# A change to a kernel

A Trainium2 kernel in Tile. Each change is traced through the code before it is run; then its result is given, and at the end why.

## The inputs

From the reference program:

~~~python
kernel_name = 'mk_xattn_ffn_d2_seqx_r4_8e1316'
~~~

The reference program's inputs, by name, type and shape:

~~~text
x: float32 [16, 112, 256]
ctx_1024: float32 [16, 375, 256]
mask_1x1xSxS2_ff0: float32 [1, 1, 112, 375]
mask_BxS_bk1: bool [16, 112]
L0_xattn_wq: float32 [256, 256]
L0_xattn_wk: float32 [256, 256]
L0_xattn_wv: float32 [256, 256]
L0_xattn_wo: float32 [256, 256]
L0_ffn_wr: float32 [8, 256]
L0_ffn_w1: float32 [8, 256, 1024]
L0_ffn_b1: float32 [8, 1024]
L0_ffn_w2: float32 [8, 1024, 256]
L0_ffn_b2: float32 [8, 256]
L1_ffn_gate_w: float32 [256, 8]
L1_ffn_w1: float32 [8, 256, 1024]
L1_ffn_w2: float32 [8, 1024, 256]
L1_ffn_w3: float32 [8, 256, 1024]
~~~

## The kernel

This version passes the check below. Parts that the changes do not touch are left out, as marked.

~~~python
from contextlib import ExitStack
import concourse.bass as bass
import concourse.tile as tile
from concourse import mybir
from concourse.masks import make_identity
from concourse._compat import with_exitstack
F32 = mybir.dt.float32
I32 = mybir.dt.int32
U32 = mybir.dt.uint32
U8 = mybir.dt.uint8
AF = mybir.ActivationFunctionType
ALU = mybir.AluOpType
AX = mybir.AxisListType
PSUM = bass.MemoryType.PSUM
DRAM = bass.MemoryType.DRAM
B, S, S2, D = 16, 112, 375, 256
H, HD = 16, 16
E, F = 8, 1024
KC = D // 128
FC = F // 128
NK, KT = 3, 125
T = B * S
TOP_K = 2
CAP = max(8, int(max(1, T * TOP_K // E) * 1.25))
NJ = CAP // S
ROWS = E * CAP
FULL = T
# ... lines 28 to 34 stand in the diff
JITTER2 = 0.02
assert CAP == NJ * S and S2 == NK * KT and CAP1 == 5 * ST and (FULL - CAP1) % (3 * ST) == 0
@with_exitstack
def xattn_ffn_kernel(ctx: ExitStack, tc: tile.TileContext, a: dict, out: bass.AP):
    nc = tc.nc
    const = ctx.enter_context(tc.tile_pool(name="const", bufs=1))
    dram = ctx.enter_context(tc.tile_pool(name="dram", bufs=1, space=DRAM))
    wpool = ctx.enter_context(tc.tile_pool(name="wpool", bufs=2))
    small = ctx.enter_context(tc.tile_pool(name="small", bufs=2))
    ident = const.tile([128, 128], F32, name="ident")
    make_identity(nc, ident)
    ones = const.tile([S, S], F32, name="ones")
    nc.gpsimd.memset(ones, 1.0)
    before = const.tile([S, S], F32, name="before")
    nc.gpsimd.affine_select(
        out=before, in_=ones, pattern=[[1, S]], compare_op=ALU.is_gt, fill=0.0, base=0, channel_multiplier=-1
    )
    iota8 = const.tile([S, E], F32, name="iota8")
    nc.gpsimd.iota(iota8, pattern=[[1, E]], base=0, channel_multiplier=0, allow_small_or_imprecise_dtypes=True)
    spare = const.tile([S, 1], F32, name="spare")
# ... lines 55 to 66 stand in the diff
    bias1 = const.tile([S, B], F32, name="bias1")
    wrT = const.tile([128, KC, E], F32, name="wrT")
    gw = const.tile([128, KC, E], F32, name="gw")
    b1T = const.tile([128, E, FC], F32, name="b1T")
    mults = const.tile([S, B, TOP_K], F32, name="mults")
    dest1 = const.tile([S, B, TOP_K], I32, name="dest1")
    macc1 = const.tile([S, B + 1, E], F32, name="macc1")
    nc.gpsimd.memset(macc1[:, 0, :], 0.0)
    most = const.tile([1, 1], I32, name="most")
    def w_in(src, e, name, pool=wpool):
        t = pool.tile([128, KC, F], F32, tag="w", name=f"{name}_{e}")
        nc.sync.dma_start(out=t, in_=src[e].rearrange("(k p) f -> p k f", p=128))
        return t
    def w_out(src, e, name, pool=wpool):
# ... lines 81 to 86 stand in the diff
        nc.vector.bn_aggr(out=mv[:, j, :], in_=st)
# ... lines 88 to 94 stand in the diff
        for _ in range(3):
            nc.gpsimd.tensor_tensor(t, r, r, ALU.mult)
            nc.gpsimd.tensor_tensor(t, t, v, ALU.mult)
            nc.gpsimd.tensor_scalar(t, t, -0.5, 1.5, ALU.mult, ALU.add)
# ... lines 99 to 106 stand in the diff
        for k in range(KC):
# ... lines 108 to 121 stand in the diff
            iota8.unsqueeze(1).unsqueeze(1).to_broadcast(full),
            num.unsqueeze(3).to_broadcast(full),
            ALU.is_equal,
# ... lines 125 to 131 stand in the diff
        return m
    def places(psum, tag, acc, t0, oh, m, n):
# ... lines 134 to 142 stand in the diff
    def scatter(name, slots, rows, src):
        inst = nc.gpsimd.indirect_dma_start(
            out=slots[:, :], out_offset=bass.IndirectOffsetOnAxis(ap=rows, axis=0), in_=src, in_offset=None
        ).ins
        if scattered[name]:
            tc.declare_no_dep(inst, group=name, reason="other rows")
# ... lines 149 to 159 stand in the diff
    c_T = [cpool.tile([128, KC, S2], F32, name=f"cT_{b}") for b in range(B)]
    with tc.tile_pool(name="aw", bufs=1) as aw, tc.tile_pool(name="ap", bufs=2) as ap, tc.tile_pool(
        name="ps_sc", bufs=4, space=PSUM
    ) as ps_sc, tc.tile_pool(name="ps_t", bufs=3, space=PSUM) as ps_t, tc.tile_pool(
        name="ps_av", bufs=1, space=PSUM
    ) as ps_av:
        wq = aw.tile([128, KC, D], F32, name="wq")
        wk = aw.tile([128, KC, D], F32, name="wk")
        wv = aw.tile([128, KC, D], F32, name="wv")
        wo = aw.tile([128, KC, D], F32, name="wo")
# ... lines 170 to 176 stand in the diff
            nc.sync.dma_start(out=c_nat[b], in_=a["ctx_1024"][b].rearrange("(c p) d -> p c d", p=KT))
        def load_x(b0, n):
            nc.sync.dma_start(out=x[:, b0 : b0 + n, :], in_=a["x"][b0 : b0 + n].rearrange("b s d -> s b d"))
        def load_w(q, t, n):
            q.dma_start(out=t, in_=a[f"L0_xattn_{n}"].rearrange("(k p) f -> p k f", p=128))
        load_c(0)
        load_w(nc.scalar, wk, "wk")
        load_x(0, 2)
        load_w(nc.scalar, wq, "wq")
        load_w(nc.sync, wv, "wv")
        nc.sync.dma_start(out=nmask, in_=a["mask_1x1xSxS2_ff0"][0, 0])
# ... lines 188 to 197 left out
        load_c(3)
        nc.sync.dma_start(out=wr_nat, in_=a["L0_ffn_wr"])
        nc.sync.dma_start(out=gw, in_=a["L1_ffn_gate_w"].rearrange("(k p) e -> p k e", p=128))
        nc.sync.dma_start(out=b1_nat, in_=a["L0_ffn_b1"].rearrange("e (k p) -> (e k) p", p=128))
        load_c(4)
        nc.sync.dma_start(out=mrow, in_=a["mask_BxS_bk1"])
        load_c(5)
        load_x(8, 4)
        for b in range(6, B):
            load_c(b)
# ... lines 208 to 217 stand in the diff
                nc.sync.dma_start(
                    out=slots[e * FULL : (e + 1) * FULL, :].rearrange("(p r) d -> p r d", p=128),
                    in_=zeros.unsqueeze(1).to_broadcast([128, FULL // 128, D]),
                )
        for v in vs:
            nc.gpsimd.memset(v, 1.0)
        band = ap.tile([128, 2, 4, HD], F32, tag="raw", name="band", bufs=1)
        nc.vector.tensor_copy(band, ident.rearrange("q (i p d) -> q p i d", i=4, p=2))
# ... lines 226 to 232 stand in the diff
            return ps_t.tile([128, 512], F32, tag="t", name=name)
        def context_T(b):
            for k in range(KC):
                ps = bank("ps_c")
                for c in range(NK):
                    nc.tensor.transpose(
                        ps[:, c * KT : (c + 1) * KT], c_nat[b][:, c, k * 128 : (k + 1) * 128], ident[:KT, :KT]
                    )
                if k:
                    nc.vector.tensor_copy(c_T[b][:, k, :], ps[:, :S2])
                else:
                    nc.scalar.copy(c_T[b][:, k, :], ps[:, :S2])
        def key_T(b, c):
            if c == 0:
                kTs[b] = ap.tile([128, KC, S2], F32, tag="kT", name="kT")
            ps = bank("ps_k")
            for k in range(KC):
                nc.tensor.matmul(
                    ps[:, :S2], wk[:, k, c * 128 : (c + 1) * 128], c_T[b][:, k, :], start=(k == 0), stop=(k == KC - 1)
                )
            nc.scalar.copy(kTs[b][:, c, :], ps[:, :S2])
# ... lines 254 to 268 left out
        def layer_norm1(g):
            mv = small.tile([S, QB, 2], F32, tag="mv1", name="mv1")
# ... lines 271 to 273 left out
        def normed1(g):
            mv, rstd = xn1[g]
# ... lines 276 to 285 left out
        def query_T(g):
            xnT = qTs[g]
            qT = qTs[g] = ap.tile([128, 2, KC, QB * S], F32, tag="qT", name="qT")
# ... lines 289 to 297 left out
            nc.vector.tensor_scalar(qT[:, 1], src, par[:, 1:2], None, ALU.mult)
        def queries_first(b):
            raw = raws.pop(b)
            ps = bank("ps_r")
            for n in range(NG):
                nc.tensor.transpose(ps[:S, n * 128 : (n + 1) * 128], raw[:, n, :], ident)
            src = ps[:S, :].rearrange("s (n i w) -> s n i w", n=NG, i=4)
            rs = small.tile([S, NG, 4, 1], F32, tag="rs", name="rs")
            nc.vector.reciprocal(rs, src[:, :, :, HD : HD + 1])
            o = ap.tile([S, NG, 4, HD], F32, tag="o", name="o", bufs=1)
            nc.vector.tensor_tensor(o, src[:, :, :, 0:HD], rs.to_broadcast([S, NG, 4, HD]), ALU.mult)
            raws[b] = o
        def heads_first(b):
            o = raws.pop(b).rearrange("s n i d -> s (n i d)")
            oTs[b] = ap.tile([128, KC, S], F32, tag="oT", name="oT", bufs=1)
            ps = bank("ps_u")
            for k in range(KC):
                nc.tensor.transpose(ps[:, k * S : (k + 1) * S], o[:, k * 128 : (k + 1) * 128], ident[:S, :S])
            nc.scalar.copy(oTs[b], ps[:, : KC * S].rearrange("p (k s) -> p k s", k=KC))
        def output(b):
            oT = oTs.pop(b)
            ps = bank("ps_o")
# ... lines 320 to 325 stand in the diff
        def normed2(b):
            mv, rstd = xn2[b]
            xn2[b] = normed(ap, mv, rstd, 0, x[:, b, :], "xn2", 6)
        def routing_T(b):
            xTs[b] = ap.tile([128, KC, S], F32, tag="xT", name="xT", bufs=1)
            ps = bank("ps_xT")
            for k in range(KC):
                nc.tensor.transpose(ps[:, k * S : (k + 1) * S], xn2[b][:, k * 128 : (k + 1) * 128], ident[:S, :S])
            nc.scalar.copy(xTs[b], ps[:, : KC * S].rearrange("p (k s) -> p k s", k=KC))
        def logits(b):
# ... lines 336 to 342 stand in the diff
                nc.tensor.matmul(ps[:S, :E], xT[:, k, :], wrT[:, k, :], start=(k == 0), stop=(k == KC - 1))
            nc.vector.tensor_copy(lgs[g][:, b - t0, :], ps[:S, :E])
# ... lines 345 to 371 stand in the diff
            qT, kT = qTs[b // QB], kTs[b]
            q0 = (b % QB) * S
            ps = []
            for i in range(4):
                r = slice(32 * i, 32 * i + 32)
                t = ps_sc.tile([S, S2], F32, tag="sc", name="ps_s")
                nc.tensor.matmul(t, qT[r, p, c, q0 : q0 + S], kT[r, c, :], start=True, stop=True)
                ps.append(t)
            return ps, small.tile([S, 4], F32, tag="nmx", name="nmx"), []
        def least(got, i):
            ps, nmx, ss = got
            s = ap.tile([S, S2], F32, tag="s", name="s", bufs=8)
            nc.vector.tensor_tensor_reduce(
                out=s, in0=ps[i], in1=nmask, scale=1.0, scalar=BIG, op0=ALU.add, op1=ALU.min,
                accum_out=nmx[:, i : i + 1],
            )
            ss.append(s)
        def exps(got, i):
            nc.scalar.activation(got[2][i], got[2][i], AF.Exp, bias=got[1][:, i : i + 1], scale=-1.0)
        def turn(k, got, c):
            pt = bank("ps_at")
            for i, s in enumerate(got[2]):
                nc.tensor.transpose(pt[:KT, i * S : (i + 1) * S], s[:, c * KT : (c + 1) * KT], ident[:S, :S])
            aT = ap.tile([KT, 4, S], F32, tag="aT", name="aT", bufs=4)
            src = pt[:KT, : 4 * S].rearrange("k (i s) -> k i s", i=4)
            if c == 1:
                nc.vector.tensor_copy(aT, src)
            else:
                nc.scalar.copy(aT, src)
            turned[k, c] = aT
        def weigh(k, c):
            b, n = divmod(k, NG)
            aT = turned.pop((k, c))
            if b not in avs:
                avs[b] = ps_av.tile([128, NG, S], F32, tag="av", name="av")
            for i in range(4):
                h = 8 * (n // 2) + 2 * i + n % 2
                nc.tensor.matmul(
                    avs[b][32 * i : 32 * i + 32, n, :],
                    vs[b % 2][:, c, h, :],
                    aT[:, i, :],
                    start=(c == 0),
                    stop=(c == NK - 1),
                )
            if n == NG - 1 and c == NK - 1:
                raws[b] = ap.tile([128, NG, S], F32, tag="raw", name="raw", bufs=1)
                nc.scalar.copy(raws[b], avs.pop(b))
        def small_T():
            mrow_f = ap.tile([B, S], F32, tag="raw", name="mrow_f", bufs=1)
# ... lines 421 to 427 stand in the diff
            nc.vector.tensor_copy(wrT, psr[:, : KC * E].rearrange("p (k e) -> p k e", e=E))
            psb = bank("psb")
            nc.tensor.transpose(psb[:, : E * FC], b1_nat, ident[: E * FC, : E * FC])
            nc.vector.tensor_copy(b1T, psb[:, : E * FC].rearrange("p (e k) -> p e k", k=FC))
        STEPS = NG * B
        beside = {}
        def put(step, place, f, *args):
            beside.setdefault((step, place), []).append((f, args))
        for b in range(B):
            if b:
                at = NG * (b - 1)
                put(at, 0, context_T, b)
                put(at + 1, 0, key_T, b, 0)
                put(at + 1, 2, value, b, 2, 1)
                put(at + 2, 0, key_T, b, 1)
                if b % QB == 0:
                    put(at - 3, 2, layer_norm1, b // QB)
                    put(at - 1, 0, normed1, b // QB)
                    put(at, 2, query_n, b // QB)
                    put(at + 3, 0, query_T, b // QB)
                put(at + 3, 1, value, b, 0, 2)
            at = NG * b
# ... lines 450 to 455 left out
        for g, (t0, n) in enumerate(GROUPS):
            at = NG * (t0 + n - 1) + 12
# ... lines 458 to 460 left out
        engines = {mybir.EngineType.PE, mybir.EngineType.Activation, mybir.EngineType.DVE}
        with tc.manual_schedule(engines=engines):
# ... lines 463 to 473 left out
            for step in range(max(at for at, _ in beside) + 1):
# ... lines 475 to 487 left out
                if now:
                    exps(got, 1)
                    least(got, 2)
                    least(got, 3)
                back = 2 <= step < STEPS + 2
                if back:
                    weigh(step - 2, 0)
                    weigh(step - 2, 1)
                if was:
                    turn(step - 1, was, 1)
                if now:
                    exps(got, 2)
                place(1)
                if now:
                    exps(got, 3)
                if back:
                    weigh(step - 2, 2)
                if was:
                    turn(step - 1, was, 2)
                place(2)
    HALVES = ((0, 3), (3, 2))
    with tc.tile_pool(name="fp", bufs=2) as fp, tc.tile_pool(name="fw", bufs=2) as fw, tc.tile_pool(name="ps_ft", bufs=2, space=PSUM) as ps_ft, tc.tile_pool(
# ... lines 510 to 516 stand in the diff
            after_scatters("xg", load)
# ... lines 518 to 523 stand in the diff
            for f in range(FC):
                ps = ps_fh.tile([128, 3 * S], F32, tag="h", name="ps_h")
                for k in range(KC):
                    nc.tensor.matmul(
                        ps[:, : nj * S],
                        w1[:, k, f * 128 : (f + 1) * 128],
                        xsT[:, k, j0 * S : (j0 + nj) * S],
                        start=(k == 0),
                        stop=(k == KC - 1),
                    )
                nc.scalar.activation(
# ... lines 535 to 551 stand in the diff
            (xs, b2), w1, w2 = nxt, w1_next, w2_next
            if e + 1 < E:
                nxt = load_slots(e + 1)
# ... lines 555 to 673 stand in the diff
    ) as vpool, tc.tile_pool(name="gw", bufs=2) as gwp, tc.tile_pool(name="ps_gh", bufs=2, space=PSUM) as ps_gh, tc.tile_pool(
        name="ps_gy", bufs=2, space=PSUM
    ) as ps_gy, tc.tile_pool(name="ps_gt", bufs=2, space=PSUM) as ps_gt:
        MAXT = 3
        def slots1(e, r0, nt):
            xs = gp.tile([ST, CAP1 // ST, D], F32, tag="xs", name="xs")
            row = e * FULL + r0
            load = nc.sync.dma_start(
                out=xs[:, :nt, :], in_=xg1[row : row + nt * ST, :].rearrange("(j p) d -> p j d", p=ST)
            )
            after_scatters("xg1", load)
            xT = gp.tile([128, KC, CAP1], F32, tag="xT", name="xT")
            for j in range(nt):
                ps = ps_gt.tile([128, KC, ST], F32, tag="t", name="ps_t")
                for k in range(KC):
                    nc.tensor.transpose(ps[:, k, :], xs[:, j, k * 128 : (k + 1) * 128], ident)
                nc.vector.tensor_copy(xT[:, :, j * ST : (j + 1) * ST], ps)
            return xT
        def hidden1(w1, w3, xT, j0, nt):
            n = nt * ST
            hT = gp.tile([128, FC, MAXT * ST], F32, tag="hT", name="hT")
            for f in range(FC):
# ... lines 696 to 726 left out
        pending = None
        xT = slots1(0, 0, CAP1 // ST)
        for e in range(E):
            w1, w3, w2 = weights1(e)
            xT_next = None
            for j0, nt in ((0, 3), (3, 2)):
                hT = hidden1(w1, w3, xT, j0, nt)
# ... lines 734 to 737 left out
                pending = (hT, w2, e * FULL + j0 * ST, nt)
            xT = xT_next
        result1(*pending)
        n_most = nc.values_load(most[0:1, 0:1], min_val=0, max_val=T)
        with tc.If(n_most > CAP1):
            for e in range(E):
                w1, w3, w2 = weights1(e)
                for r0 in range(CAP1, FULL, MAXT * ST):
                    hT = hidden1(w1, w3, slots1(e, r0, MAXT), 0, MAXT)
                    result1(hT, w2, e * FULL + r0, MAXT)
        for t in range(B):
            for k in range(TOP_K):
                yt = gp.tile([S, D], F32, tag="yt", name="yt", bufs=8)
                nc.gpsimd.indirect_dma_start(
                    out=yt,
                    out_offset=None,
                    in_=yg1[:, :],
                    in_offset=bass.IndirectOffsetOnAxis(ap=dest1[:, t, k : k + 1], axis=0),
# ... lines 756 to 781 left out
~~~

## The check

Each version is built for the chip and then run in the instruction-level simulator with its race detector on. The run must end, and the outputs must be finite and agree with the reference within bounds. A version can fail by a data race, a semaphore race, a deadlock, NaN or inf, wrong values, a read of memory that it has not written, or a refusal by the build. The simulator fills memory that was never written with NaN and refuses most reads of bytes that still belong to an earlier tile. Tile gives a tile its slot at its first write; tiles of one tag take their slots in the order in which the code first writes them, while other ready work may be reordered; a deadlock over slots is found when the kernel is built. The race detector takes semaphore waits and drains, with what follows from them, as order. Queue order serves between TensorE's matmuls and transposes, except in the row-tile case below; on another engine it does not order a compute instruction's write after an earlier compute instruction's read, whatever the distance. It also counts as data races, when nothing orders them, two engines on one PSUM bank and 32-partition quadrant, reads included; two matmuls from different row tiles of one tiling mode into one bank and quadrant; and two Pool instructions in which different Q7 cores both read or both write the same 16 partitions, the cores being counted from each operand's start partition. A wait on an engine's compute instruction covers its earlier compute instructions. Most reads of SBUF or PSUM bytes last written under another tensor's name are refused, padding included.

## Change 1, to the kernel above

~~~diff
--- before.py
+++ after.py
@@ -28,7 +28,8 @@
 CAP1 = 640
 ST = 128
 NG = 4
-G = 4
+GROUPS = ((0, 4), (4, 4), (8, 4), (12, 2), (14, 1), (15, 1))
+W = D + 4
 EPS = 1e-5
 NEG_BIG = 1.0e9
 BIG = 3.0e38
@@ -55,12 +56,18 @@
     nc.gpsimd.iota(spare, pattern=[[0, 1]], base=ROWS, channel_multiplier=1, allow_small_or_imprecise_dtypes=True)
     zeros = const.tile([128, D], F32, name="zeros")
     nc.gpsimd.memset(zeros, 0.0)
-    xg = dram.tile([ROWS + S, D], F32, name="xg")
-    yg = dram.tile([ROWS + S, D], F32, name="yg")
+    empty = const.tile([S, NJ, W - D], F32, name="empty")
+    nc.gpsimd.memset(empty, 0.0)
+    nc.gpsimd.iota(
+        empty[:, :, W - D - 1], pattern=[[S, NJ]], base=T, channel_multiplier=1, allow_small_or_imprecise_dtypes=True
+    )
+    numbers = const.tile([S, B], F32, name="numbers")
+    nc.gpsimd.iota(numbers, pattern=[[S, B]], base=0, channel_multiplier=1, allow_small_or_imprecise_dtypes=True)
+    xg = dram.tile([ROWS + S, W], F32, name="xg")
+    xd = dram.tile([T + CAP, D], F32, name="xd")
     xg1 = dram.tile([E * FULL, D], F32, name="xg1")
     yg1 = dram.tile([E * FULL, D], F32, name="yg1")
     x = const.tile([S, B, D], F32, name="x")
-    gates = const.tile([S, B, TOP_K], F32, name="gates")
     dest = const.tile([S, B, TOP_K], I32, name="dest")
     macc = const.tile([S, B + 1, E], F32, name="macc")
     nc.gpsimd.memset(macc[:, 0, :], 0.0)
@@ -81,6 +88,8 @@
         t = pool.tile([128, FC, D], F32, tag="w", name=f"{name}_{e}")
         nc.sync.dma_start(out=t, in_=src[e].rearrange("(k p) d -> p k d", p=128))
         return t
+    def of_group(n, shape, name, dtype=F32):
+        return small.tile([S, 4, *shape], dtype, tag=name, name=name, bufs=3)[:, :n]
     def stats(mv, j, xt):
         st = small.tile([S, 6], F32, tag="st", name="st")
         nc.vector.bn_stats(out=st, in_=xt)
@@ -88,7 +97,7 @@
     def rstd_of(mv, n):
         v = small.tile([S, n], F32, tag=f"var{n}", name="var")
         nc.vector.tensor_scalar(v, mv[:, :, 1], EPS, None, ALU.add)
-        r = small.tile([S, n], F32, tag=f"rstd{n}", name="rstd")
+        r = small.tile([S, n], F32, tag=f"rstd{n}", name="rstd", bufs=4)
         nc.vector.tensor_scalar(r.bitcast(I32), v.bitcast(I32), 1, None, ALU.arith_shift_right)
         nc.vector.tensor_scalar(r.bitcast(I32), r.bitcast(I32), -1.0, float(0x5F3759DF), ALU.mult, ALU.add)
         t = small.tile([S, n], F32, tag=f"newton{n}", name="newton")
@@ -99,8 +108,8 @@
             nc.gpsimd.tensor_tensor(r, r, t, ALU.mult)
         return r
     def normed(pool, mv, rstd, j, xt, tag, bufs=2):
-        xn = pool.tile([S, D], F32, tag=tag, name=tag, bufs=bufs)
-        nc.vector.tensor_scalar(xn, xt, mv[:, j, 0:1], rstd[:, j : j + 1], ALU.subtract, ALU.mult)
+        xn = pool.tile([S, W], F32, tag=tag, name=tag, bufs=bufs)
+        nc.vector.tensor_scalar(xn[:, :D], xt, mv[:, j, 0:1], rstd[:, j : j + 1], ALU.subtract, ALU.mult)
         return xn
     def transposed(psum, tag, dst, src):
         ps = psum.tile([128, KC, S], F32, tag=tag, name="ps_t")
@@ -108,14 +117,14 @@
             nc.tensor.transpose(ps[:, k, :], src[:, k * 128 : (k + 1) * 128], ident[:S, :S])
         nc.scalar.copy(dst, ps)
     def top2(lg, n):
-        srt = small.tile([S, n, 8], F32, tag=f"srt{n}", name="srt")
-        ind = small.tile([S, n, 8], U32, tag=f"ind{n}", name="ind")
+        srt = of_group(n, [8], "srt")
+        ind = of_group(n, [8], "ind", U32)
         for j in range(n):
             nc.vector.max(srt[:, j, :], lg[:, j, :])
             nc.vector.max_index(ind[:, j, :], srt[:, j, :], lg[:, j, :])
-        num = small.tile([S, n, TOP_K], F32, tag=f"num{n}", name="num")
+        num = of_group(n, [TOP_K], "num")
         nc.vector.tensor_copy(num, ind[:, :, 0:TOP_K])
-        oh = small.tile([S, n, TOP_K, E], F32, tag=f"oh{n}", name="oh")
+        oh = of_group(n, [TOP_K, E], "oh")
         full = [S, n, TOP_K, E]
         nc.vector.tensor_tensor(
             oh,
@@ -125,7 +134,7 @@
         )
         return srt, num, oh
     def choices(acc, t0, oh, n):
-        m = small.tile([S, n, E], F32, tag=f"m{n}", name="m")
+        m = of_group(n, [E], "m")
         nc.vector.tensor_tensor(m, oh[:, :, 0, :], oh[:, :, 1, :], ALU.add)
         for j in range(n):
             nc.vector.tensor_tensor(acc[:, t0 + j + 1, :], acc[:, t0 + j, :], m[:, j, :], ALU.add)
@@ -134,9 +143,9 @@
         psp = psum.tile([S, n, E], F32, tag=tag, name="ps_p")
         nc.tensor.matmul(psp, before, m, start=True, stop=False)
         nc.tensor.matmul(psp, ones, acc[:, t0 : t0 + n, :], start=False, stop=True)
-        pr = small.tile([S, n, TOP_K, E], F32, tag=f"pr{n}", name="pr")
+        pr = of_group(n, [TOP_K, E], "pr")
         nc.vector.tensor_tensor(pr, oh, psp.unsqueeze(2).to_broadcast([S, n, TOP_K, E]), ALU.mult)
-        pos = small.tile([S, n, TOP_K], F32, tag=f"pos{n}", name="pos")
+        pos = of_group(n, [TOP_K], "pos")
         nc.vector.tensor_reduce(pos, pr, AX.X, ALU.add)
         return pos
     scattered = {"xg": [], "xg1": []}
@@ -149,11 +158,24 @@
         tc.add_to_no_dep_group(name, inst)
         scattered[name].append(inst)
     def after_scatters(name, load):
-        for inst in scattered[name]:
+        wait_for(load.ins, scattered[name])
+    def wait_for(inst, others):
+        for other in others:
             tc.add_manual_dep(
-                load.ins, inst.name,
-                mybir.DependencyInfo(mybir.DependencyClass.Sync, mybir.DependencyReason.DATA), reason="slots",
-            )
+                inst, other.name,
+                mybir.DependencyInfo(mybir.DependencyClass.Sync, mybir.DependencyReason.DATA), reason="order",
+            )
+    def add_to_tokens(name, e, total, token, y, added):
+        inst = nc.gpsimd.indirect_dma_start(
+            out=total[:, :], out_offset=bass.IndirectOffsetOnAxis(ap=token, axis=0), in_=y, in_offset=None,
+            compute_op=ALU.add,
+        ).ins
+        group = f"{name}{e}"
+        if added[-1]:
+            tc.declare_no_dep(inst, group=group, reason="other rows")
+        tc.add_to_no_dep_group(group, inst)
+        wait_for(inst, added[-2])
+        added[-1].append(inst)
     cstack = ExitStack()
     cpool = cstack.enter_context(tc.tile_pool(name="cpool", bufs=1))
     c_nat = [cpool.tile([KT, NK, D], F32, name=f"c_{b}") for b in range(B)]
@@ -170,7 +192,7 @@
         nmask = aw.tile([S, S2], F32, name="nmask")
         mrow = aw.tile([B, S], U8, name="mrow")
         wr_nat = ap.tile([E, D], F32, tag="xn2", name="wr_nat", bufs=6)
-        b1_nat = aw.tile([E * FC, 128], F32, name="b1_nat")
+        b1_nat = ap.tile([E * FC, 128], F32, tag="xT", name="b1_nat", bufs=1)
         vs = [aw.tile([KT, NK, H, 2 * HD], F32, name=f"v_{i}") for i in range(2)]
         par = aw.tile([128, 2], F32, name="par")
         def load_c(b):
@@ -208,10 +230,19 @@
             if b == 9:
                 load_x(12, 4)
         nc.sync.dma_start(
-            out=xg[0:ROWS, :].rearrange("(p r) d -> p r d", p=128),
+            out=xg[0:ROWS, :D].rearrange("(r p) d -> p r d", p=128),
             in_=zeros.unsqueeze(1).to_broadcast([128, ROWS // 128, D]),
         )
-        nc.sync.dma_start(out=yg[ROWS : ROWS + S, :], in_=zeros[:S, :])
+        for e in range(E):
+            nc.sync.dma_start(
+                out=xg[e * CAP : (e + 1) * CAP, D:W].rearrange("(j p) d -> p j d", p=S), in_=empty
+            )
+        based = [
+            nc.sync.dma_start(
+                out=xd[T : T + CAP, :].rearrange("(j p) d -> p j d", p=S),
+                in_=zeros[:S].unsqueeze(1).to_broadcast([S, NJ, D]),
+            ).ins
+        ]
         w1_next, w2_next = w_in(a["L0_ffn_w1"], 0, "w1"), w_out(a["L0_ffn_w2"], 0, "w2")
         for slots in (xg1, yg1):
             for e in range(E):
@@ -226,7 +257,6 @@
         nc.vector.tensor_reduce(par, band.rearrange("q p i d -> q p (i d)"), AX.X, ALU.add)
         nc.vector.tensor_scalar(par, par, -1.0 / HD**0.5, None, ALU.mult)
         QB = 2
-        GROUPS = ((0, 4), (4, 4), (8, 4), (12, 2), (14, 1), (15, 1))
         group_of = {b: g for g, (t0, n) in enumerate(GROUPS) for b in range(t0, t0 + n)}
         qTs, kTs, avs, raws, oTs, xTs, xn1, xn2, lgs, routed, turned = ({} for _ in range(11))
         def bank(name):
@@ -320,6 +350,7 @@
             for k in range(KC):
                 nc.tensor.matmul(ps[:S, :D], oT[:, k, :], wo[:, k, :], start=(k == 0), stop=(k == KC - 1))
             nc.vector.tensor_tensor(x[:, b, :], ps[:S, :D], x[:, b, :], ALU.add)
+            based.append(nc.sync.dma_start(out=xd[b * S : (b + 1) * S, :], in_=x[:, b, :]).ins)
             mv = small.tile([S, 1, 2], F32, tag="mv2", name="mv2")
             stats(mv, 0, x[:, b, :])
             xn2[b] = mv, rstd_of(mv, 1)
@@ -336,7 +367,7 @@
             g = group_of[b]
             t0, n = GROUPS[g]
             if b == t0:
-                lgs[g] = small.tile([S, n, E], F32, tag=f"lg{n}", name="lg")
+                lgs[g] = of_group(n, [E], "lg")
             xT = xTs.pop(b)
             ps = bank("ps_l")
             for k in range(KC):
@@ -345,27 +376,34 @@
         def route_a(g):
             t0, n = GROUPS[g]
             srt, num, oh = top2(lgs.pop(g), n)
-            routed[g] = srt, num, oh, choices(macc, t0, oh, n)
+            e2 = of_group(n, [], "e2")
+            nc.vector.tensor_tensor(e2, srt[:, :, 1], srt[:, :, 0], ALU.subtract)
+            nc.scalar.activation(e2, e2, AF.Exp)
+            m = choices(macc, t0, oh, n)
+            info = of_group(n, [W - D], "info")
+            den = of_group(n, [], "den")
+            nc.vector.tensor_scalar(den, e2, 1.0, None, ALU.add)
+            nc.vector.reciprocal(den, den)
+            nc.vector.tensor_tensor(info[:, :, 0], e2, den, ALU.mult)
+            nc.vector.tensor_tensor(info[:, :, 1], den, info[:, :, 0], ALU.subtract)
+            nc.vector.tensor_copy(info[:, :, 2], num[:, :, 0])
+            nc.vector.tensor_copy(info[:, :, 3], numbers[:, t0 : t0 + n])
+            for j in range(n):
+                nc.scalar.copy(xn2[t0 + j][:, D:W], info[:, j, :])
+            routed[g] = num, oh, m
         def route_b(g):
             t0, n = GROUPS[g]
-            srt, num, oh, m = routed.pop(g)
+            num, oh, m = routed.pop(g)
             pos = places(ps_t, "t", macc, t0, oh, m, n)
-            keep = small.tile([S, n, TOP_K], F32, tag=f"keep{n}", name="keep")
+            keep = of_group(n, [TOP_K], "keep")
             nc.vector.tensor_scalar(keep, pos, float(CAP), None, ALU.is_lt)
-            row = small.tile([S, n, TOP_K], F32, tag=f"row{n}", name="row")
+            row = of_group(n, [TOP_K], "row")
             nc.vector.scalar_tensor_tensor(row, num, float(CAP), pos, ALU.mult, ALU.add)
             nc.vector.scalar_tensor_tensor(row, row, spare, keep, ALU.subtract, ALU.mult)
             nc.vector.tensor_scalar(dest[:, t0 : t0 + n, :], row, spare, None, ALU.add)
             for j in range(n):
                 for k in range(TOP_K):
                     scatter("xg", xg, dest[:, t0 + j, k : k + 1], xn2[t0 + j])
-            e2 = small.tile([S, n], F32, tag=f"e2{n}", name="e2")
-            nc.vector.tensor_tensor(e2, srt[:, :, 1], srt[:, :, 0], ALU.subtract)
-            nc.scalar.activation(e2, e2, AF.Exp)
-            den = small.tile([S, n], F32, tag=f"den{n}", name="den")
-            nc.vector.tensor_scalar(den, e2, 1.0, None, ALU.add)
-            nc.vector.reciprocal(gates[:, t0 : t0 + n, 0], den)
-            nc.vector.tensor_tensor(gates[:, t0 : t0 + n, 1], e2, gates[:, t0 : t0 + n, 0], ALU.mult)
         def scores(k):
             b, n = divmod(k, NG)
             c, p = n // 2, n % 2
@@ -421,7 +459,7 @@
             nc.vector.tensor_copy(mrow_f, mrow)
             psm = bank("psm")
             nc.tensor.transpose(psm[:S, :B], mrow_f, ident[:B, :B])
-            nc.vector.tensor_scalar(bias1, psm[:S, :B], NEG_BIG, -NEG_BIG, ALU.mult, ALU.add)
+            nc.vector.tensor_scalar(bias1, psm[:S, :B], -NEG_BIG, NEG_BIG, ALU.mult, ALU.add)
             psr = bank("psr")
             for k in range(KC):
                 nc.tensor.transpose(psr[:, k * E : (k + 1) * E], wr_nat[:, k * 128 : (k + 1) * 128], ident[:E, :E])
@@ -510,7 +548,7 @@
         name="ps_fh", bufs=3, space=PSUM
     ) as ps_fh, tc.tile_pool(name="ps_fy", bufs=2, space=PSUM) as ps_fy:
         def load_slots(e):
-            t = fp.tile([S, NJ, D], F32, tag="xs", name="xs")
+            t = fp.tile([S, NJ, W], F32, tag="xs", name="xs")
             load = nc.sync.dma_start(
                 out=t, in_=xg[e * CAP : (e + 1) * CAP, :].rearrange("(j p) d -> p j d", p=S)
             )
@@ -518,6 +556,13 @@
             b2 = fp.tile([S, D], F32, tag="b2", name="b2")
             nc.sync.dma_start(out=b2, in_=a["L0_ffn_b2"][e : e + 1, :].to_broadcast([S, D]))
             return t, b2
+        def weights_of(xs, e):
+            gate = fp.tile([S, NJ], F32, tag="gate", name="gate", bufs=3)
+            nc.vector.scalar_tensor_tensor(gate, xs[:, :, D + 2], float(e), xs[:, :, D + 1], ALU.is_equal, ALU.mult)
+            nc.vector.tensor_tensor(gate, gate, xs[:, :, D], ALU.add)
+            token = fp.tile([S, NJ], I32, tag="token", name="token", bufs=3)
+            nc.vector.tensor_copy(token, xs[:, :, D + 3])
+            return gate, token
         def hidden0(xsT, w1, e, half):
             j0, nj = HALVES[half]
             hT = fp.tile([128, FC, 3 * S], F32, tag="hT", name="hT")
@@ -535,17 +580,21 @@
                     hT[:, f, : nj * S], ps[:, : nj * S], AF.Gelu_apprx_tanh, bias=b1T[:, e, f : f + 1]
                 )
             return hT
-        def result0(hT, w2, b2, y, half):
+        added = [based]
+        def result0(e, hT, w2, b2, half, gate, token):
             j0, nj = HALVES[half]
+            if half == 0:
+                added.append([])
             for j in range(nj):
                 ps = ps_fy.tile([S, D], F32, tag="y", name="ps_y")
                 for f in range(FC):
                     nc.tensor.matmul(
                         ps, hT[:, f, j * S : (j + 1) * S], w2[:, f, :], start=(f == 0), stop=(f == FC - 1)
                     )
-                nc.vector.tensor_tensor(y[:, j0 + j, :], ps, b2, ALU.add)
-        def store0(e, y):
-            nc.sync.dma_start(out=yg[e * CAP : (e + 1) * CAP, :].rearrange("(j p) d -> p j d", p=S), in_=y)
+                y = fp.tile([S, D], F32, tag="y", name="y", bufs=4)
+                nc.vector.tensor_tensor(y, ps, b2, ALU.add)
+                nc.vector.tensor_scalar(y, y, gate[:, j0 + j : j0 + j + 1], None, ALU.mult)
+                add_to_tokens("xd", e, xd, token[:, j0 + j : j0 + j + 1], y, added)
         nxt = load_slots(0)
         pending = None
         for e in range(E):
@@ -555,119 +604,187 @@
                 pool = wpool if e % 2 else fw
                 w1_next = w_in(a["L0_ffn_w1"], e + 1, "w1", pool)
                 w2_next = w_out(a["L0_ffn_w2"], e + 1, "w2", pool)
+            gate, token = weights_of(xs, e)
             xsT = fp.tile([128, KC, CAP], F32, tag="xsT", name="xsT")
             for j in range(NJ):
                 ps = ps_ft.tile([128, KC, S], F32, tag="t", name="ps_t")
                 for k in range(KC):
                     nc.tensor.transpose(ps[:, k, :], xs[:, j, k * 128 : (k + 1) * 128], ident[:S, :S])
                 nc.vector.tensor_copy(xsT[:, :, j * S : (j + 1) * S], ps)
-            y = fp.tile([S, NJ, D], F32, tag="y", name="y")
             for half in range(2):
                 hT = hidden0(xsT, w1, e, half)
                 if pending is not None:
-                    result0(*pending[0])
-                    if pending[1] is not None:
-                        store0(*pending[1])
-                pending = ((hT, w2, b2, y, half), (e, y) if half else None)
-        result0(*pending[0])
-        store0(*pending[1])
+                    result0(*pending)
+                pending = (e, hT, w2, b2, half, gate, token)
+        result0(*pending)
     with tc.tile_pool(name="bp", bufs=2) as bp, tc.tile_pool(name="ps_bs", bufs=2, space=PSUM) as ps_bs, tc.tile_pool(
         name="ps_bt", bufs=3, space=PSUM
     ) as ps_bt, tc.tile_pool(name="ps_bo", bufs=2, space=PSUM) as ps_bo, tc.tile_pool(
         name="ps_bl", bufs=1, space=PSUM
     ) as ps_bl:
-        def combine(t):
-            for k in range(TOP_K):
-                yt = bp.tile([S, D], F32, tag="yt", name="yt", bufs=6)
-                nc.gpsimd.indirect_dma_start(
-                    out=yt,
-                    out_offset=None,
-                    in_=yg[:, :],
-                    in_offset=bass.IndirectOffsetOnAxis(ap=dest[:, t, k : k + 1], axis=0),
-                )
-                nc.vector.scalar_tensor_tensor(
-                    x[:, t, :], yt, gates[:, t, k : k + 1], x[:, t, :], ALU.mult, ALU.add
-                )
-        def route1(g):
-            rstd = rstd_of(mv4s[g], G)
-            psl = ps_bl.tile([S, G, E], F32, tag="l", name="ps_l")
-            xns = []
-            for j in range(G):
-                b = g * G + j
-                xn = normed(bp, mv4s[g], rstd, j, x[:, b, :], "xn2", 6)
-                xns.append(xn)
-                xT = bp.tile([128, KC, S], F32, tag="xT", name="xT")
-                transposed(ps_bt, "t", xT, xn)
-                for k in range(KC):
-                    nc.tensor.matmul(
-                        psl[:, j, :], xT[:, k, :], gw[:, k, :], start=(k == 0), stop=(k == KC - 1)
-                    )
-            lg = small.tile([S, G, E], F32, tag="lg", name="lg")
-            nc.vector.tensor_copy(lg, psl)
-            srt, num, oh = top2(lg, G)
-            full = [S, G, TOP_K, E]
+        LOADS = ((0, 1), (1, 3), (4, 4), (8, 4), (12, 4))
+        for t0, n in LOADS:
+            load = nc.sync.dma_start(
+                out=x[:, t0 : t0 + n, :], in_=xd[t0 * S : (t0 + n) * S, :].rearrange("(b s) d -> s b d", s=S)
+            )
+            wait_for(load.ins, added[-1])
+        norm3, xn3, qTs, ss, aTs, pos_ = {}, {}, {}, {}, {}, {}
+        mv4s, norm4, xn4, xT4, lgs, routed = {}, {}, {}, {}, {}, {}
+        group_of = {b: g for g, (t0, n) in enumerate(GROUPS) for b in range(t0, t0 + n)}
+        def layer_norm3(i):
+            t0, n = LOADS[i]
+            mv = bp.tile([S, n, 2], F32, tag=f"mv3{n}", name="mv3")
+            for j in range(n):
+                stats(mv, j, x[:, t0 + j, :])
+            rstd = rstd_of(mv, n)
+            for j in range(n):
+                norm3[t0 + j] = mv, rstd, j
+        def normed3(b):
+            xn3[b] = normed(bp, *norm3.pop(b), x[:, b, :], "xn3", 3)
+        def query(b):
+            xn = xn3.pop(b)
+            ps = ps_bt.tile([128, 512], F32, tag="t", name="ps_q")
+            for k in range(KC):
+                nc.tensor.transpose(ps[:, k * S : (k + 1) * S], xn[:, k * 128 : (k + 1) * 128], ident[:S, :S])
+            qTs[b] = bp.tile([128, KC, S], F32, tag="qT", name="qT")
+            nc.scalar.activation(
+                qTs[b], ps[:, : KC * S].rearrange("p (k s) -> p k s", k=KC), AF.Copy, scale=-1.0 / D**0.5
+            )
+        def scores(b):
+            qT = qTs.pop(b)
+            ps = ps_bs.tile([S, S2], F32, tag="s", name="ps_s")
+            for k in range(KC):
+                nc.tensor.matmul(ps, qT[:, k, :], c_T[b][:, k, :], start=(k == 0), stop=(k == KC - 1))
+            s = bp.tile([S, S2], F32, tag="s", name="s", bufs=3)
+            nm = small.tile([S, 1], F32, tag="nm", name="nm", bufs=3)
+            nc.vector.tensor_tensor_reduce(
+                out=s, in0=ps, in1=bias1[:, b : b + 1].to_broadcast([S, S2]), scale=1.0, scalar=BIG,
+                op0=ALU.add, op1=ALU.min, accum_out=nm,
+            )
+            ss[b] = s, nm, small.tile([S, 1], F32, tag="sm", name="sm", bufs=4)
+        def exps(b):
+            s, nm, sm = ss[b]
+            nc.scalar.activation(s, s, AF.Exp, bias=nm, scale=-1.0, accum_out=sm)
+        def turn(b):
+            s, _, sm = ss.pop(b)
+            ps = ps_bt.tile([128, 512], F32, tag="t", name="ps_at")
+            for c in range(NK):
+                nc.tensor.transpose(ps[:KT, c * S : (c + 1) * S], s[:, c * KT : (c + 1) * KT], ident[:S, :S])
+            aT = bp.tile([KT, NK, S], F32, tag="aT", name="aT", bufs=3)
+            nc.scalar.copy(aT, ps[:KT, : NK * S].rearrange("k (c s) -> k c s", c=NK))
+            aTs[b] = aT, sm
+        def weigh(b):
+            aT, sm = aTs.pop(b)
+            po = ps_bo.tile([S, D], F32, tag="o", name="ps_o")
+            for c in range(NK):
+                nc.tensor.matmul(po, aT[:, c, :], c_nat[b][:, c, :], start=(c == 0), stop=(c == NK - 1))
+            pos_[b] = po, sm
+        def finish(b):
+            po, sm = pos_.pop(b)
+            rs = small.tile([S, 1], F32, tag="rs", name="rs")
+            nc.vector.reciprocal(rs, sm)
+            nc.vector.scalar_tensor_tensor(x[:, b, :], po, rs, x[:, b, :], ALU.mult, ALU.add)
+            g = group_of[b]
+            t0, n = GROUPS[g]
+            if b == t0:
+                mv4s[g] = bp.tile([S, n, 2], F32, tag=f"mv4{n}", name="mv4")
+            stats(mv4s[g], b - t0, x[:, b, :])
+            if b == t0 + n - 1:
+                norm4[g] = rstd_of(mv4s[g], n)
+        def normed4(b):
+            g = group_of[b]
+            xn4[b] = normed(bp, mv4s[g], norm4[g], b - GROUPS[g][0], x[:, b, :], "xn4", 9)
+        def routing_T(b):
+            ps = ps_bt.tile([128, 512], F32, tag="t", name="ps_xT")
+            for k in range(KC):
+                nc.tensor.transpose(ps[:, k * S : (k + 1) * S], xn4[b][:, k * 128 : (k + 1) * 128], ident[:S, :S])
+            xT4[b] = bp.tile([128, KC, S], F32, tag="xT", name="xT", bufs=3)
+            nc.scalar.copy(xT4[b], ps[:, : KC * S].rearrange("p (k s) -> p k s", k=KC))
+        def logits(b):
+            g = group_of[b]
+            t0, n = GROUPS[g]
+            if b == t0:
+                lgs[g] = of_group(n, [E], "lg")
+            xT = xT4.pop(b)
+            ps = ps_bl.tile([S, 4 * E], F32, tag="l", name="ps_l")
+            for k in range(KC):
+                nc.tensor.matmul(ps[:, :E], xT[:, k, :], gw[:, k, :], start=(k == 0), stop=(k == KC - 1))
+            nc.scalar.copy(lgs[g][:, b - t0, :], ps[:, :E])
+        def route_a(g):
+            t0, n = GROUPS[g]
+            lg = lgs.pop(g)
+            srt, num, oh = top2(lg, n)
+            routed[g] = lg, srt, num, oh, choices(macc1, t0, oh, n)
+        def route_b(g):
+            t0, n = GROUPS[g]
+            lg, srt, num, oh, m = routed[g]
+            pos = places(ps_bl, "l", macc1, t0, oh, m, n)
+            nc.vector.scalar_tensor_tensor(dest1[:, t0 : t0 + n, :], num, float(FULL), pos, ALU.mult, ALU.add)
+            for j in range(n):
+                for k in range(TOP_K):
+                    scatter("xg1", xg1, dest1[:, t0 + j, k : k + 1], xn4[t0 + j][:, :D])
+        def route_c(g):
+            t0, n = GROUPS[g]
+            lg, srt, num, oh, m = routed.pop(g)
+            full = [S, n, TOP_K, E]
             thr = srt[:, :, 0:TOP_K].unsqueeze(3).to_broadcast(full)
-            ab = small.tile([S, G, E], F32, tag="ab", name="ab")
+            ab = of_group(n, [E], "ab")
             nc.vector.scalar_tensor_tensor(ab, lg, -1.0, lg, ALU.mult, ALU.max)
-            f = small.tile(full, F32, tag="f", name="f")
+            f = of_group(n, [TOP_K, E], "f")
             nc.vector.tensor_tensor(f, ab.unsqueeze(2).to_broadcast(full), thr, ALU.max)
-            d = small.tile(full, F32, tag="d", name="d")
+            d = of_group(n, [TOP_K, E], "d")
             nc.vector.tensor_tensor(d, thr, lg.unsqueeze(2).to_broadcast(full), ALU.subtract)
-            keep = small.tile(full, F32, tag="keep1", name="keep")
+            keep = of_group(n, [TOP_K, E], "keep1")
             nc.vector.scalar_tensor_tensor(keep, f, JITTER2, d, ALU.mult, ALU.is_ge)
             nc.vector.tensor_tensor(keep[:, :, 1, :], keep[:, :, 1, :], oh[:, :, 0, :], ALU.is_gt)
             nc.vector.tensor_scalar(d, d, 0.0, None, ALU.max)
             nc.scalar.activation(d, d, AF.Exp, scale=-1.0)
             nc.vector.tensor_tensor(d, d, keep, ALU.mult)
-            t0 = g * G
-            mult = mults[:, t0 : t0 + G, :]
+            mult = mults[:, t0 : t0 + n, :]
             nc.vector.tensor_reduce(mult, d, AX.X, ALU.add)
             nc.vector.reciprocal(mult, mult)
-            pos = places(ps_bl, "l", macc1, t0, oh, choices(macc1, t0, oh, G), G)
-            nc.vector.scalar_tensor_tensor(dest1[:, t0 : t0 + G, :], num, float(FULL), pos, ALU.mult, ALU.add)
-            for j in range(G):
-                for k in range(TOP_K):
-                    scatter("xg1", xg1, dest1[:, t0 + j, k : k + 1], xns[j])
-        def attend(b, qT):
-            ps = ps_bs.tile([S, S2], F32, tag="s", name="ps_s")
-            for k in range(KC):
-                nc.tensor.matmul(ps, qT[:, k, :], c_T[b][:, k, :], start=(k == 0), stop=(k == KC - 1))
-            s = bp.tile([S, S2], F32, tag="s", name="s", bufs=3)
-            nc.vector.tensor_scalar(s, ps, 1.0 / D**0.5, bias1[:, b : b + 1], ALU.mult, ALU.add)
-            nm = small.tile([S, 1], F32, tag="nm", name="nm")
-            nc.vector.tensor_reduce(nm, s, AX.X, ALU.max, negate=True)
-            sm = small.tile([S, 1], F32, tag="sm", name="sm")
-            nc.scalar.activation(s, s, AF.Exp, bias=nm, accum_out=sm)
-            rs = small.tile([S, 1], F32, tag="rs", name="rs")
-            nc.vector.reciprocal(rs, sm)
-            pt = ps_bt.tile([KT, NK, S], F32, tag="t", name="ps_at")
-            for c in range(NK):
-                nc.tensor.transpose(pt[:, c, :], s[:, c * KT : (c + 1) * KT], ident[:S, :S])
-            aT = bp.tile([KT, NK, S], F32, tag="aT", name="aT")
-            nc.vector.tensor_copy(aT, pt)
-            po = ps_bo.tile([S, D], F32, tag="o", name="ps_o")
-            for c in range(NK):
-                nc.tensor.matmul(po, aT[:, c, :], c_nat[b][:, c, :], start=(c == 0), stop=(c == NK - 1))
-            nc.vector.scalar_tensor_tensor(x[:, b, :], po, rs, x[:, b, :], ALU.mult, ALU.add)
-        mv4s = {}
-        for g in range(B // G):
-            mv4s[g] = bp.tile([S, G, 2], F32, tag="mv4", name="mv4")
-            mv3 = small.tile([S, G, 2], F32, tag="mv", name="mv3")
-            for j in range(G):
-                combine(g * G + j)
-                stats(mv3, j, x[:, g * G + j, :])
-            rstd = rstd_of(mv3, G)
-            for j in range(G):
-                b = g * G + j
-                xn = normed(bp, mv3, rstd, j, x[:, b, :], "xn")
-                qT = bp.tile([128, KC, S], F32, tag="qT", name="qT")
-                transposed(ps_bt, "t", qT, xn)
-                attend(b, qT)
-                stats(mv4s[g], j, x[:, b, :])
-            route1(g)
-        pst = ps_bl.tile([S, G, E], F32, tag="l", name="ps_n")
-        nc.tensor.matmul(pst[:, 0, :], ones, macc1[:, B, :], start=True, stop=True)
-        nc.vector.tensor_reduce(most, pst[0:1, 0, :], AX.X, ALU.max)
+        beside = {}
+        def put(step, f, *args):
+            beside.setdefault(step, []).append((f, args))
+        for i, (t0, n) in enumerate(LOADS):
+            if t0 >= 4:
+                put(t0 - 4, layer_norm3, i)
+        for g, (t0, n) in enumerate(GROUPS):
+            at = t0 + n - 1 + (4 if n > 2 else 3)
+            for j in range(n):
+                put(at + j // 2, normed4, t0 + j)
+                put(at + 1 + j // 2, routing_T, t0 + j)
+                put(at + 2 + j // 2, logits, t0 + j)
+            at += 2 + (n - 1) // 2
+            put(at + 1, route_a, g)
+            put(at + 2, route_b, g)
+            put(at + 3, route_c, g)
+        engines = {mybir.EngineType.PE, mybir.EngineType.Activation, mybir.EngineType.DVE}
+        with tc.manual_schedule(engines=engines):
+            layer_norm3(0)
+            layer_norm3(1)
+            normed3(0)
+            query(0)
+            for step in range(max(beside) + 1):
+                if step < B:
+                    scores(step)
+                if step + 1 < B:
+                    normed3(step + 1)
+                if 1 <= step <= B:
+                    turn(step - 1)
+                if 2 <= step < B + 2:
+                    weigh(step - 2)
+                if step + 1 < B:
+                    query(step + 1)
+                if step < B:
+                    exps(step)
+                if 2 <= step < B + 2:
+                    finish(step - 2)
+                for f, args in beside.get(step, ()):
+                    f(*args)
+            pst = ps_bl.tile([S, 4 * E], F32, tag="l", name="ps_n")
+            nc.tensor.matmul(pst[:, :E], ones, macc1[:, B, :], start=True, stop=True)
+            nc.vector.tensor_reduce(most, pst[0:1, :E], AX.X, ALU.max)
     cstack.close()
     with tc.tile_pool(name="gp", bufs=2) as gp, tc.tile_pool(
         name="vpool", bufs=2
~~~

### Trace

1. Hunks in order.
- Constants: `G` goes, `GROUPS` moves up, `W = 260`.
- const and dram: adds `empty` [112,5,4], `numbers`, `xd` [2352,256]; `xg` widens to W; `yg` and `gates` go.
- `of_group`: [S,4,...] tiles with bufs=3, cut to n; used in `top2`, `choices`, `places`, `logits`, `route_a`, `route_b`, `route_c`.
- `rstd` gets bufs=4; `normed` tiles become [S,W].
- `wait_for`, `add_to_tokens`: manual Sync edges, accumulating scatter into `xd`.
- `b1_nat` moves to `ap`, tag "xT", bufs=1.
- Fills of `xg[:, :D]`, `xg[:, D:W]`, spare rows of `xd`.
- `output` stores `x[:, b, :]` into `xd`.
- `route_a` writes `info` into `xn2[...][:, D:W]`.
- `bias1` changes sign.
- `load_slots` reads W columns; `weights_of` and `result0` scale and scatter-add.
- The `bp` phase becomes a manual schedule with `LOADS`.

2. Sizes. T=1792, CAP=int(448*1.25)=560, NJ=5, ROWS=4480=35*128. The zero fill `(r p)` with p=128 gives [128,35,256], matching `zeros`: 35 runs of 1 KiB per partition. The `empty` fill writes rows j*112+p, columns 256 to 259, 560 runs of 16 bytes per expert. The two fills touch different columns. `xd` has T+CAP=2352 rows; the fill covers 1792 to 2351 and `output` covers 0 to 1791.

3. Pool writes to `empty`. `memset(empty, 0.0)` and then `iota` on `empty[:, :, 3]`, both from partition 0, so each Q7 core keeps its own 16 partitions. The value is 1792+p+112j, a distinct spare row for each slot. `numbers[p,b]` is p+112b, the row of that token in `xd`. Both are written before their readers, and Tile tracks them.

4. Are columns D:W of `xn2` written before the scatter reads all 260? `normed` writes `xn[:, :D]`, `route_a` writes `xn2[t0 + j][:, D:W]`, and `route_b` pops `routed[g]`, which only `route_a` sets, so the copy comes first. `xn3`, `xn4` are read as `[:, :D]` or 128-column slices. The lines of `normed1` and `query_n` are left out.

5. Gate arithmetic. With e2=exp(s1-s0): info0=g1, info1=g0-g1, info2=first expert, info3=token. `weights_of` gives (first==e)*(g0-g1)+g1, so g0 for the first choice and g1 for the second. An empty slot gives gate 0 and a spare token. A dropped choice lands on `xg` row ROWS+p, which no load reads; before, it gathered a zero row of `yg`. The sums agree.

6. Are indices unique in one accumulating DMA? The Trainium skill, "DMA: Bandwidth & Descriptors", states that repeated destination rows lose addends, and that an accumulate beside another access of the same bytes must follow its semaphore. The two choices of a token differ, so it sits once per expert, and spare rows differ per slot. The five scatters of one expert therefore touch disjoint rows, which justifies `declare_no_dep`.

7. Order between experts. `added=[based]`; at e=0, half 0, `added.append([])`, so `added[-2]` is `based`: 17 DMAs, all awaited. The call order is (0,0),(0,1),(1,0) up to (7,1), so each scatter of expert e waits on all five of e-1. The `LOADS` DMAs wait on `added[-1]`, the five of expert 7, and the chain carries the rest. Those loads overwrite `x`; the stores that read `x` lie at the head of the same chain.

8. Slot tags in `fp`. `gate` and `token` of e are read until `result0(e, half 1)`, emitted inside trip e+1: two live, bufs=3. `xs` of e is read only in trip e: two live, bufs=2. `b2` of e+1 is written in trip e and needs the slot of e-1, released by `result0(e-1, half 1)`. This lifetime is as long as before, and VectorE releases it from work that needs only weights of e-1, loaded earlier. `y` with bufs=4 waits on scatters that depend only on earlier work: their `y` and `token`, and the scatters of the expert before (`based` at e=0). No cycle appears.

9. Does `b1_nat` under tag "xT" block `routing_T`? It is loaded first; `small_T` transposes it and frees the slot. The place of `small_T` in the manual order (lines 458 to 460) is left out. `mrow_f` and `wr_nat` already share tags "raw" and "xn2" with later tiles; for "xT" the printed lines show no conflict. The slot grows from 896 bytes not at all, since `b1_nat` takes 512.

10. SBUF in the attention phase. `xn2` grows 16 bytes, 32 padded, times 6, and `empty` adds 96. `b1_nat` frees 512. Most `of_group` tags replace three sizes at bufs=2 (7 units twice, 14) by 4 units three times, 12; `ab`, `f`, `d` and `keep1` had one size and go from 8 to 12. `info` is new and small. The total cannot be formed, and the growth is near zero.

11. PSUM in the `bp` phase: 2+3+2+1=8 banks. `places` asks tag "l" for [S,n,8], at most 128 bytes. `ps_l` is read by ScalarE and released before the next write; at step 11 the order is `route_b(0)`, then later logits. Each tile has one reading engine. `po` of b is written in `weigh` and read in `finish` in the same step.

12. Schedule by hand. `finish(b)` runs at step b+2. Group 0: `finish(3)` at 5, `normed4` at 7,8, logits at 9,10, routes at 11,12,13; this corrects step 11, where `route_b(0)` belongs to step 12. Group 1: at=11, routes 15,16,17. Group 2: `normed4` at 15,16, routes 19,20,21. Group 3 (n=2): at=16, logits 18, routes 19,20,21. Group 4: at=17, logits 19, routes 20,21,22. Group 5: at=18, logits 20, routes 21,22,23. `route_a` keeps group order, so `macc1` chains correctly.

13. Tag `xn4`, bufs=9. At step 15, 4 to 7 are live plus 8,9. At step 16 the list runs `route_b(1)`, then 10,11,12,13; by step 18, 8 to 15 make eight live. Slots of 4 to 7 free after the scatters issued at step 16. Nine suffice.

14. Tag "lg", bufs=3, now held until `route_c`. `lgs[1]` is written at step 13 and freed at 17; `lgs[2]` written at 17, freed at 21; `lgs[3]` written at 18, freed at 21; `lgs[4]` written at 19, freed at 22; `lgs[5]` written at step 20. At step 20, groups 2, 3 and 4 hold all three slots. The write is `nc.scalar.copy(lgs[g][:, b - t0, :], ps[:, :E])` on ScalarE. The first release needs the VectorE reads of `lg` in `route_c(2)` at step 21.

15. Is that a cycle? The VectorE order is fixed by `manual_schedule`. Step 20 lists `route_b(2)`, `route_b(3)`, `route_a(4)`, `logits(15)`. Step 21 lists `route_c(2)`, `route_c(3)`, `route_b(4)`, `route_a(5)`. In `route_c(2)` the reads of `lg` (`ab`, `d`) come before its Exp and need nothing from ScalarE, so VectorE reaches them and frees `lgs[2]`. The copy of `lgs[5]` then runs, the Exp follows, and `route_b(4)` gets bank "l". No cycle forms. Whether the builder accepts a write placed before the release in program order, the Trainium skill does not say.

16. Tags "srt" and "oh", bufs=3: groups 2,3 written at 19, group 4 at 20, group 5 at 21 after `route_c(2)` in the list. These fit. `mv41` holds groups 4,5 with bufs=2. `mv34` and `mv44` see three tiles with bufs=2: `layer_norm3(2,3,4)` at steps 0,4,8, and the first is freed by `normed3(7)` at step 6. `rstd4` is written at 0,4,5,8,9,13; at step 9 the live ones are those of 4 (until 10), 8 and 9. Four suffice. `sm` lives two steps.

17. Softmax sign. s=-scores/16+bias1, with bias1=1e9(1-mask); nm=min(s); exp(-s+nm) equals the old form. On a masked row both forms round to 1e9 in size and give uniform weights.

18. No certain fault was found. The riskiest new access is the scatter-add into `xd`, closed by `wait_for(inst, added[-2])` and `wait_for(load.ins, added[-1])`. Next comes the fourth "lg" tile, closed by the early reads in `route_c(2)`; a slot deadlock there is the likeliest failure. The forecast is a pass.

Verdict before the run: it passes the check (chance of passing: 62 in 100).

### Result

The version passed the check.

## Why change 1 passed

A near version deadlocked:

~~~text
DeadlockException: Deadlock detected!
Tile v1_2_8938 (needed by I-8939, InstDMACopy from kernel.py::83) is waiting for a slot of tag 'w' of pool 'wpool' (bufs=2); all of that tag's slots are held by v1_0_8502, v3_0_8504.
Tile rstd_7474 (needed by I-7475, InstTensorScalarPtr from kernel.py::99) is waiting for a slot of tag 'rstd4' of pool 'small' (bufs=2); all of that tag's slots are held by rstd_7279, rstd_7425.
If the tiles on a line above must be live at the same time, raise bufs= for their tag or give some of them another tag.
  line 884, in kernel: with tile.TileContext(nc) as tc:
~~~

From that version to this one (the hunks that bear on the fault; 3 others are left out):

~~~diff
--- before.py
+++ after.py
@@ -96,5 +98,5 @@
         v = small.tile([S, n], F32, tag=f"var{n}", name="var")
         nc.vector.tensor_scalar(v, mv[:, :, 1], EPS, None, ALU.add)
-        r = small.tile([S, n], F32, tag=f"rstd{n}", name="rstd")
+        r = small.tile([S, n], F32, tag=f"rstd{n}", name="rstd", bufs=4)
         nc.vector.tensor_scalar(r.bitcast(I32), v.bitcast(I32), 1, None, ALU.arith_shift_right)
         nc.vector.tensor_scalar(r.bitcast(I32), r.bitcast(I32), -1.0, float(0x5F3759DF), ALU.mult, ALU.add)
~~~

The place that the near version tests is tag `rstd4` in the new `bp` schedule, where `tc.manual_schedule` fixes VectorE's order. It is written at steps 0, 4, 8 (`layer_norm3`) and 5, 9, 13 (`finish`).

The tile of step 0 is last read by `normed3(7)` at step 6, and the tile of step 4 by `normed3(11)` at step 10. So `finish(3)` at step 5 writes a third live tile. Three are live again at steps 8 and 9, and never more. `name="rstd", bufs=4` covers this; bufs=3 is not run.

The near version lacks that `bufs=4` and takes the `bufs=2` of `small`. The third write is a VectorE instruction that waits for a slot. That slot is freed only by a later VectorE read, which closes a cycle. The message states the rule: tiles live together need as many slots. It names `rstd_7474` waiting on `rstd_7279` and `rstd_7425`, likely the tiles of steps 5, 0 and 4. The build gave no program.

The `wpool` line is likely a consequence, since the readers of those weights come after the stalled phase; the lines of `weights1` are left out.

The starting kernel needed no extra slot in this phase, because each `rstd_of(..., G)` result was consumed before the next was written.

The trace in hindsight. Step 16 decided it: its write steps 0, 4, 5, 8, 9, 13 and "Four suffice" hold. It counted live tiles only at step 9, while three are first live at step 5, and step 18 left `rstd4` unranked.

Step 11 is false in "at step 11 the order is `route_b(0)`": step 11 holds `route_a(0)`, and `route_b(0)` runs at 12, as step 12 corrected.

The pass settles step 15's doubt: the build accepts the fourth "lg" tile with bufs=3. It also settles, for the build and the simulator, steps 4 and 9, which rested on left-out lines, and step 10, whose space total was never formed. The scatter-add on a chip is not run.

To carry over. When a change moves work into a manual schedule, list for each tag the step of every first write and last read, and compare the peak of live tiles with `bufs`. A surplus tile deadlocks when its write stands ahead of the releasing read on the same engine.
